# A change to a kernel

A Trainium2 kernel in raw Bass. Each change is traced through the code before it is run; then its result is given, and at the end why.

## The inputs

The reference program's inputs, by name, type and shape:

~~~text
x: float32 [8, 256, 128]
ctx_2048: float32 [8, 1601, 256]
mask_BxS2_if0: int32 [8, 1601]
mask_BxS2_ik0: int32 [8, 1601]
L0_attn_Wk: float32 [32, 128]
L0_attn_Wv: float32 [32, 128]
L0_attn_Wq: float32 [32, 128]
L0_attn_Wo: float32 [128, 32]
L0_attn_ckw: float32 [32, 4]
L0_attn_ckb: float32 [32]
L0_attn_cvw: float32 [32, 4]
L0_attn_cvb: float32 [32]
L0_attn_cqw: float32 [32, 4]
L0_attn_cqb: float32 [32]
L0_attn_mW1: float32 [32, 32]
L0_attn_mW2: float32 [32, 32]
L0_attn_aW: float32 [32, 128]
L0_attn_ab: float32 [32]
L0_attn_eW: float32 [32, 128]
L0_attn_eb: float32 [32]
L0_attn_tW: float32 [32, 128]
L0_attn_tb: float32 [32]
L0_attn_norm_g: float32 [128]
L0_attn_gW: float32 [128, 128]
L0_attn_gb: float32 [128]
L0_xattn_W_in: float32 [128, 128]
L0_xattn_b_in: float32 [128]
L0_xattn_g_res: float32 [128]
L0_xattn_g_init: float32 [256]
L0_ffn_Wr: float32 [128, 64]
L0_ffn_br: float32 [64]
L0_ffn_Wup: float32 [64, 128, 32]
L0_ffn_bup: float32 [64, 32]
L0_ffn_Wgate: float32 [64, 128, 32]
L0_ffn_bgate: float32 [64, 32]
L0_ffn_Wdown: float32 [64, 32, 128]
L0_ffn_bdown: float32 [64, 128]
L1_attn_W_qkv: float32 [128, 384]
L1_attn_b_qkv: float32 [384]
L1_attn_W_out: float32 [128, 128]
L1_attn_b_out: float32 [128]
L1_xattn_Wq: float32 [128, 1024]
L1_xattn_Wkv: float32 [256, 2048]
L1_xattn_null_kv: float32 [2, 64]
L1_xattn_Wout: float32 [1024, 128]
L1_xattn_ln_scale: float32 [128]
L1_xattn_ln_bias: float32 [128]
L1_ffn_router_w: float32 [128, 16]
L1_ffn_router_b: float32 [16]
L1_ffn_w_gate: float32 [16, 128, 176]
L1_ffn_w_up: float32 [16, 128, 176]
L1_ffn_w_down: float32 [16, 176, 128]
L1_ffn_sw_gate: float32 [128, 176]
L1_ffn_sw_up: float32 [128, 176]
L1_ffn_sw_down: float32 [176, 128]
L2_attn_wq0: float32 [128, 128]
L2_attn_wq1: float32 [128, 128]
L2_attn_wk0: float32 [128, 128]
L2_attn_wk1: float32 [128, 128]
L2_attn_wv: float32 [128, 128]
L2_attn_wo: float32 [128, 128]
L2_attn_l0: float32 [8]
L2_attn_l1: float32 [8]
L2_attn_l2: float32 [8]
L2_attn_l3: float32 [8]
L2_attn_ln_w: float32 [16, 8]
L2_attn_ln_b: float32 [16, 8]
L2_xattn_b: float32 [1]
L2_ffn_slot_init: float32 [64, 128]
L2_ffn_w1: float32 [256, 64]
L2_ffn_b1: float32 [64]
L2_ffn_w2: float32 [64, 64]
L2_ffn_b2: float32 [64]
L2_ffn_tau: float32 [1]
L2_ffn_Wih: float32 [384, 128]
L2_ffn_Whh: float32 [384, 128]
L2_ffn_bih: float32 [384]
L2_ffn_bhh: float32 [384]
L2_ffn_wq: float32 [128, 32]
L2_ffn_bq: float32 [32]
L2_ffn_wk: float32 [128, 32]
L2_ffn_bk: float32 [32]
L2_ffn_wv: float32 [128, 128]
L2_ffn_bv: float32 [128]
L2_ffn_ln_g: float32 [128]
L2_ffn_ln_b: float32 [128]
L2_ffn_wvp: float32 [128, 128]
L2_ffn_bvp: float32 [128]
L2_ffn_wo: float32 [128, 128]
L2_ffn_bo: float32 [128]
L3_attn_W_attn: float32 [128, 384]
L3_attn_b_attn: float32 [384]
L3_attn_W_proj: float32 [128, 128]
L3_attn_b_proj: float32 [128]
L3_xattn_w_qkv: float32 [384, 128]
L3_xattn_w_proj: float32 [128, 128]
L3_xattn_b_proj: float32 [128]
L3_ffn_w_gate: float32 [384, 128]
L3_ffn_w_up: float32 [384, 128]
L3_ffn_w_down: float32 [128, 384]
~~~

## The kernel

This version passes the check below. Parts that the changes do not touch are left out, as marked.

~~~python
from contextlib import ExitStack
import concourse.bass as bass
from concourse import mybir
F32 = mybir.dt.float32
BF16 = mybir.dt.bfloat16
I32 = mybir.dt.int32
ALU = mybir.AluOpType
ACT = mybir.ActivationFunctionType
AX = mybir.AxisListType
P = 128
B = 8
S = 256
D = 128
T = B * S
NT = T // P
BT = S // P
BANK = 512
SC = 1601
CD = 256
# ... lines 20 to 22 left out
class Chain:
    def __init__(self, eng, sem):
        self.eng, self.sem, self.n = eng, sem, 0
    def __call__(self, ins):
        self.n += 1
        ins.then_inc(self.sem, 1)
        self.eng.wait_ge(self.sem, self.n)
class Env:
    def __init__(self, nc, dram, ctx):
        self.nc, self.dram = nc, dram
        self.ctx_parts = None
        self.x_tok = ctx.enter_context(nc.sbuf_tensor("x_tok", [P, NT, D], F32))
        self.x_feat = ctx.enter_context(nc.sbuf_tensor("x_feat", [P, T], F32))
        self.branch = ctx.enter_context(nc.sbuf_tensor("branch", [P, NT, D], F32))
        self.ident = ctx.enter_context(nc.sbuf_tensor("ident", [P, P], F32))
        self.ps = ctx.enter_context(nc.psum_tensor("ps", [P, 8, BANK], F32))
        self.arena = ctx.enter_context(nc.sbuf_tensor("arena", [P, ARENA], F32))
        self.top = 0
# ... lines 41 to 60 left out
    def __init__(self, tile, pieces):
        self.tile, self.at = tile, {}
        col = 0
        for name, rows, cols in pieces:
            self.at[name] = (rows, col, cols)
            col += cols
# ... lines 67 to 72 left out
    def __init__(self, env, ctx, name):
        self.env, self.nc, self.ctx, self.name = env, env.nc, ctx, name
        self.sems = []
        ctx.callback(self.clear)
    def sb(self, name, shape, dt=F32):
        self.ctx.callback(self.env.release, self.env.top)
        return self.env.take(shape, dt)
    def sem(self, name):
        self.sems.append(self.nc.alloc_semaphore(f"{self.name}_{name}"))
        return self.sems[-1]
# ... lines 83 to 89 left out
    x_tok, x_feat, ident, ps = env.x_tok, env.x_feat, env.ident, env.ps
    with ExitStack() as ctx:
        st = Stage(env, ctx, "load")
# ... lines 93 to 112 left out
    x_tok, x_feat, branch, ident, ps = env.x_tok, env.x_feat, env.branch, env.ident, env.ps
    with ExitStack() as ctx:
        st = Stage(env, ctx, name)
# ... lines 116 to 119 left out
        dve_own, moments_ready, std_ready = st.sem("dve_own"), st.sem("moments_ready"), st.sem("std_ready")
# ... lines 121 to 163 left out
LAYOUT = {}
STAGE_FUNCS = {}
EXTRA = {}
HM = 32
CH = 64
NCH = S // CH
# ... lines 170 to 192 left out
    ps, x_feat = env.ps, env.x_feat
    W = m["W"]
    with ExitStack() as ctx:
        st = Stage(env, ctx, "mem_in")
# ... lines 197 to 201 left out
        loaded, proj_ready, gate_in = st.sem("loaded"), st.sem("proj_ready"), st.sem("gate_in")
# ... lines 203 to 205 left out
        dve_own, act_own = st.sem("dve_own"), st.sem("act_own")
# ... lines 207 to 302 left out
    ps = env.ps
    W = m["W"]
    last = c == NCH - 1
    cut = lambda name: m[name][:, :].rearrange("p (b c t) -> p b c t", c=NCH, t=CH)[:, :, c, :]
    kT, v2T, qT, qA, qB, A, Bc = (cut(n) for n in ("kT", "v2T", "qT", "qA", "qB", "A", "Bc"))
    M, R, E = cut("M"), cut("R"), cut("E")
    bank = lambda n, rows=HM, w=CH: ps[0:rows, n, :].rearrange("p (b t) -> p b t", t=w)
    with ExitStack() as ctx:
        st = Stage(env, ctx, f"chunk{c}")
        feat = lambda n: st.sb(n, [HM, B, CH])
        sig, h0, tmp, dsilu, dp, da, h, hA, hB = (feat(n) for n in
                                                  ("sig", "h0", "tmp", "dsilu", "dp", "da", "h", "hA", "hB"))
# ... lines 315 to 329 left out
        dve_own = st.sem("dve_own")
        block = st.block()
        ident = env.ident
# ... lines 333 to 450 left out
    ps = env.ps
    W = m["W"]
    with ExitStack() as ctx:
        st = Stage(env, ctx, "mem_out")
# ... lines 455 to 458 left out
        dve_own = st.sem("dve_own")
# ... lines 460 to 494 left out
        st = Stage(env, ctx, "mem")
# ... lines 496 to 499 left out
        for n, low in (("M", "soft_a"), ("R", "soft_b")):
# ... lines 501 to 537 left out
    ps, x_feat, x_tok, branch = env.ps, env.x_feat, env.x_tok, env.branch
    with ExitStack() as ctx:
        st = Stage(env, ctx, "depool")
# ... lines 541 to 681 left out
GR = 64
# ... lines 683 to 706 left out
    nc, ps, x_feat, ident = env.nc, env.ps, env.x_feat, env.ident
    W = e["W"]
    with ExitStack() as ctx:
        st = Stage(env, ctx, "rank")
        prob = st.sb("prob", [P, NT, E0])
# ... lines 712 to 875 left out
    ps, x_feat, ident, branch = env.ps, env.x_feat, env.ident, env.branch
    W = e["W"]
    with ExitStack() as ctx:
        st = Stage(env, ctx, "mlp0")
# ... lines 880 to 945 left out
        st = Stage(env, ctx, "exp0")
# ... lines 947 to 971 left out
    ps, x_feat, ident, branch = env.ps, env.x_feat, env.ident, env.branch
    with ExitStack() as ctx:
        st = Stage(env, ctx, "linatt")
# ... lines 975 to 1095 left out
    ps, x_feat, ident = env.ps, env.x_feat, env.ident
    with ExitStack() as ctx:
        st = Stage(env, ctx, "route")
        buf = lambda n: st.sb(n, [P, NT, E1])
        prob, rest, eq, seen, m1, both, weight = (buf(n) for n in
                                                  ("prob", "rest", "eq", "seen", "m1", "both", "weight"))
        by_e, run = st.sb("by_e", [P, E1 * NT]), st.sb("run", [P, E1 * NT])
# ... lines 1103 to 1171 left out
    ps, x_feat, ident, branch = env.ps, env.x_feat, env.ident, env.branch
# ... lines 1173 to 1179 left out
        st = Stage(env, ctx, "mlp1")
# ... lines 1181 to 1260 left out
    def __init__(self, st, nk, tiles, vd, q_of, k_of, v_of, out_of, unroll, head_col=None, stack=None, values=None):
        self.rows = stack or P
        self.values = values
        self.unroll = unroll
        self.env, self.nc, self.ps = st.env, st.nc, st.env.ps
        self.nk, self.tiles, self.vd = nk, tiles, vd
        self.q_of, self.k_of, self.v_of, self.head_col, self.out_of = q_of, k_of, v_of, head_col, out_of
        self.groups = [tiles[i:i + 4] for i in range(0, len(tiles), 4)]
        assert len(self.groups) == 4 and nk <= SCORE_BANKS * BANK
        self.qm = st.sb("qm", [self.rows, 2, P], BF16 if stack else F32)
        self.nmax = st.sb("nmax", [P, 2, 2])
        self.nmall = st.sb("nmall", [P, 2])
        self.rsum = st.sb("rsum", [P, 2, 2])
        self.rall = st.sb("rall", [P, 2])
        self.rinv = st.sb("rinv", [P, 2])
        self.prob = st.sb("prob", [P, 2, nk])
        self.oT = st.sb("oT", [vd, 2, P])
        self.probT = [st.sb(f"probT{k}", [P, 4 * P]) for k in range(2)]
        self.qm_ready, self.s_ready, self.halves_max = st.sem("qm_ready"), st.sem("s_ready"), st.sem("halves_max")
        self.max_ready, self.exp_done, self.t_ready = st.sem("max_ready"), st.sem("exp_done"), st.sem("t_ready")
        self.even_copied, self.odd_copied = st.sem("even_copied"), st.sem("odd_copied")
        self.even_used, self.odd_used, self.o_read = st.sem("even_used"), st.sem("odd_used"), st.sem("o_read")
        self.oT_ready, self.back_turned = st.sem("oT_ready"), st.sem("back_turned")
# ... lines 1284 to 1290 left out
        qt = k % 2
# ... lines 1292 to 1297 left out
    def pe_scores(self, pe, u, k, c):
        qt = k % 2
        if c == 0:
            pe.wait_ge(self.qm_ready, u + 1)
        pe.wait_ge(self.exp_done, 2 * u + c + 1)
        lo, hi = self.half(c)
        for c0 in range(lo, hi, BANK):
            c1 = min(c0 + BANK, hi)
            ins = pe.matmul(self.flat[:, c0:c1], self.qm[:, qt, :], self.k_of(u, k, c0, c1), start=True,
                            stop=True)
        ins.then_inc(self.s_ready, 1)
    def pe_turn(self, pe, u, k, g):
        qt = k % 2
# ... lines 1311 to 1313 left out
        for i, (c, rows) in enumerate(self.groups[g]):
# ... lines 1315 to 1317 left out
    def pe_values(self, pe, u, k, g):
        pe.wait_ge(self.even_copied if g % 2 == 0 else self.odd_copied, 2 * u + g // 2 + 2)
        if g == 0:
            pe.wait_ge(self.oT_ready, u + 3)
            if self.values is not None and k % 2 == 0:
                pe.wait_ge(self.values.ready, u // 2 + 1)
        for i, (c, rows) in enumerate(self.groups[g]):
            t = 4 * g + i
            ins = pe.matmul(self.ps[0:self.vd, 6, 0:P], self.v_of(u, k, t, rows),
                            self.probT[g % 2][0:rows, i * P:(i + 1) * P],
                            start=(t == 0), stop=(t == len(self.tiles) - 1))
        ins.then_inc(self.even_used if g % 2 == 0 else self.odd_used, 1)
# ... lines 1330 to 1332 left out
    def pe_back(self, pe, k):
        pe.transpose(self.ps[:, 7, 0:self.vd], self.oT[:, k % 2, :], self.env.ident[0:self.vd, 0:self.vd]
                     ).then_inc(self.back_turned, 1)
    def pe_rest(self, pe, u, k, ahead, before=True):
# ... lines 1337 to 1354 left out
        qt = k % 2
# ... lines 1356 to 1364 left out
        spans = []
        for i, (c, rows) in enumerate(self.groups[g]):
# ... lines 1367 to 1370 left out
        for a, b, rows in spans:
# ... lines 1372 to 1383 left out
        qt = k % 2
        dve.wait_ge(self.s_ready, 2 * u + c + 5)
        lo, hi = self.half(c)
# ... lines 1387 to 1395 left out
        qt = k % 2
# ... lines 1397 to 1405 left out
    def dve_out(self, dve, u, k):
        qt = k % 2
        dve.wait_ge(self.back_turned, u + 1)
        dve.tensor_scalar(self.out_of(u, k), self.ps[:, 7, 0:self.vd], self.rinv[:, qt:qt + 1], None, ALU.mult
                          ).then_inc(self.o_read, 1)
# ... lines 1411 to 1416 left out
    def run_pool(self, pool, heads, new_head=None):
        self.start_pool(pool)
        def body(i, first):
            for j in range(self.unroll):
                if new_head:
                    new_head(i * self.unroll + j, j)
                for qt in range(2):
                    self.pool_unit(pool, 2 * (i * self.unroll + j) + qt, 2 * j + qt)
                if self.values is not None:
                    self.values.copy(pool, i * self.unroll + j, j, self)
        self.bodies(pool, heads, body, False)
    def run_pe(self, pe, heads, new_head=None):
# ... lines 1429 to 1444 left out
    def run_act(self, act, heads, new_head=None):
# ... lines 1446 to 1463 left out
    def run_dve(self, dve, heads, new_head=None):
# ... lines 1465 to 1492 left out
class HeadValues:
    def __init__(self, st, att_tiles, vd, v, heads, n_full, rest):
        self.v, self.vd, self.heads, self.n_full, self.rest = v, vd, heads, n_full, rest
        self.slots = [st.sb(f"vh{k}", [P, att_tiles, vd]) for k in range(2)]
        self.ready = st.sem("vh_ready")
    def of(self, u, k, t, rows):
        return self.slots[k // 2 % 2][0:rows, t, :]
    def copy(self, pool, h, j, att):
        pool.wait_ge(att.oT_ready, 2 * h + 1)
        src = self.v[:, bass.ds(h // self.heads % 2, 1), :, bass.ds(h % self.heads * self.vd, self.vd)]
        src = src.rearrange("p o t d -> p (o t) d")
        slot = self.slots[j % 2]
        ins = None
        for t0, t1, rows in spans_of(self.n_full, self.rest, self.slots[0].shape[1]):
            ins = pool.tensor_copy(slot[0:rows, t0:t1, :], src[0:rows, t0:t1, :])
        ins.then_inc(self.ready, 1)
def spans_of(n_full, rest, n):
    out = [(0, n_full, P), (n_full, n_full + 1, rest)]
    if n > n_full + 1:
        out.append((n_full + 1, n, P))
    return out
PARTS = 3
TERMS = ((0, 0), (1, 0), (0, 1), (2, 0), (1, 1), (0, 2))
GROUP = 8
def split_to_dram(env, name, chunks, rows, cols, stores, source=None, load=None):
    with ExitStack() as ctx:
        st = Stage(env, ctx, name)
        held = st.sb("held", [rows, 2, cols]) if load else None
        rest = st.sb("rest", [rows, 2, cols])
        part = st.sb("part", [rows, 2, PARTS, cols], BF16)
        high_ready, rest_ready, mid_ready, low_ready = (st.sem(n) for n in
                                                        ("high_ready", "rest_ready", "mid_ready", "low_ready"))
        loaded = [st.sem("loaded_even"), st.sem("loaded_odd")]
# ... lines 1526 to 1529 left out
        def _(sp):
            def fetch(i):
                if load and i < chunks:
                    if i >= 2:
                        sp.wait_ge(rest_ready, i - 1)
                    sp.dma_start(held[:, i % 2, :], load(i)).then_inc(loaded[i % 2], 16)
            fetch(0)
            for i in range(chunks):
                fetch(i + 1)
                for n, ready in enumerate((high_ready, mid_ready, low_ready)):
                    sp.wait_ge(ready, i + 1)
                    sp.dma_start(stores(i, n), part[:, i % 2, n, :]).then_inc(stored[i % 2], 16)
            for n in range(min(chunks, 2)):
                sp.wait_ge(stored[n], 48 * ((chunks - n + 1) // 2))
        @block.scalar
        def _(act):
            for i in range(chunks):
                if load:
                    act.wait_ge(loaded[i % 2], 16 * (i // 2 + 1))
                if i >= 2:
                    act.wait_ge(stored[i % 2], 48 * (i // 2))
                act.activation(part[:, i % 2, 0, :], x_of(i), ACT.Copy).then_inc(high_ready, 1)
                act.wait_ge(rest_ready, i + 1)
                act.activation(part[:, i % 2, 1, :], rest[:, i % 2, :], ACT.Copy).then_inc(mid_ready, 1)
        @block.vector
        def _(dve):
            for i in range(chunks):
# ... lines 1557 to 1559 left out
                dve.tensor_tensor(rest[:, i % 2, :], x_of(i), part[:, i % 2, 0, :], ALU.subtract).then_inc(rest_ready, 1)
                dve.wait_ge(mid_ready, i + 1)
                dve.tensor_tensor(part[:, i % 2, 2, :], rest[:, i % 2, :], part[:, i % 2, 1, :], ALU.subtract
                                  ).then_inc(low_ready, 1)
def split_context(env):
    if env.ctx_parts is not None:
        return
    env.ctx_parts = env.nc.dram_tensor("ctx_parts", (PARTS, B, D, SC), BF16, kind="Internal").ap()
    split_to_dram(env, "split_ctx", B, D, SC, lambda i, n: env.ctx_parts[n, i, :, :],
                  load=lambda i: env.dram["ctx_feat"][i, 0:D, :])
# ... lines 1570 to 1575 stand in the diff
WEIGHTS[7] = [("b", B, 1)]
def layout7(i, np):
    return {"b": np.broadcast_to(np.asarray(i["L2_xattn_b"]), (B, 1))}
LAYOUT[7] = layout7
CTX_BOTH = {"ctx": lambda i, np: np.asarray(i["ctx_2048"]),
            "ctx_feat": lambda i, np: np.asarray(i["ctx_2048"]).transpose(0, 2, 1)}
EXTRA[7] = {**CTX_BOTH, "key_mask": lambda i, np: np.asarray(i["mask_BxS2_ik0"])}
def stage7(env):
    nc, branch, x_feat = env.nc, env.branch, env.x_feat
    mask_parts = nc.dram_tensor("mask_parts", (PARTS, B, SC), BF16, kind="Internal").ap()
    q_parts = nc.dram_tensor("memory_q_parts", (PARTS, D, T), BF16, kind="Internal").ap()
    split_context(env)
    with ExitStack() as ctx:
        st = Stage(env, ctx, "memory_mask")
        W = Pack(st.sb("w", [P, slab_cols(WEIGHTS[7])]), WEIGHTS[7])
        mask_i = st.sb("mask_i", [B, SC], I32)
        mask = st.sb("mask", [B, SC])
        scaled = st.sb("scaled", [P, T])
        with ExitStack() as inner:
            sm = Stage(env, inner, "memory_term")
            loaded, own = sm.sem("loaded"), sm.sem("own")
            block = sm.block()
            @block.sync
            def _(sp):
                sp.dma_start(W.tile[:, :], env.dram["w7"]).then_inc(loaded, 16)
                sp.dma_start(mask_i[:, :], env.dram["key_mask"]).then_inc(loaded, 16)
            @block.vector
            def _(dve):
                link = Chain(dve, own)
                dve.wait_ge(loaded, 32)
                link(dve.tensor_copy(mask[:, :], mask_i[:, :]))
                link(dve.tensor_scalar(mask[:, :], mask[:, :], -1.0, 1.0, ALU.mult, ALU.add))
                dve.tensor_scalar(mask[:, :], mask[:, :], MASKED, W("b"), ALU.mult, ALU.add)
                dve.tensor_scalar(scaled[:, :], x_feat[:, :], HD2 ** -0.5, None, ALU.mult)
# ... lines 1610 to 1670 stand in the diff
INNER = 2 * HP * HW
KN = SC + 1
PAIRW = 5 * P
WEIGHTS[4] = [("pairs", P, HP * PAIRW), ("half_scale", P, 2), ("null_k", P, 1), ("null_v", P, P),
              ("wout", P, HP * D), ("ln_scale", P, D), ("ln_bias", P, D)]
def layout4(i, np):
    a = lambda n: np.asarray(i["L1_xattn_" + n])
    rep = lambda v: np.broadcast_to(v, (P, v.shape[-1]))
    wk, wv = a("Wkv")[:, 0:INNER].reshape(2, P, HP, P), a("Wkv")[:, INNER:].reshape(2, P, HP, P)
    pairs = np.stack([a("Wq").reshape(P, HP, P), wk[0], wk[1], wv[0], wv[1]], 2).reshape(P, HP * PAIRW)
    half = (np.arange(P)[:, None] // HW == np.arange(2)[None, :])
    return {"pairs": pairs, "half_scale": np.where(half, np.float32(HW ** -0.5), np.float32(0)),
# ... lines 1683 to 1687 left out
def wide_output(env, W, o):
    ps, branch, ident = env.ps, env.branch, env.ident
    with ExitStack() as ctx:
        st = Stage(env, ctx, "wide_out")
        oT = [st.sb(f"oT{k}", [P, HP * P]) for k in range(2)]
# ... lines 1693 to 1695 left out
        moments_ready, std_ready, dve_own = st.sem("moments_ready"), st.sem("std_ready"), st.sem("dve_own")
# ... lines 1697 to 1717 left out
        def _(act):
            for t in range(NT):
# ... lines 1720 to 1722 left out
                act.activation(oT[t % 2][:, :], ps[:, 2 * (t % 2):2 * (t % 2) + 2, :].rearrange("p n c -> p (n c)"),
                               ACT.Copy).then_inc(copied, 1)
# ... lines 1725 to 1747 left out
def stage4(env):
    ps, branch, x_feat = env.ps, env.branch, env.x_feat
    with ExitStack() as ctx:
        st = Stage(env, ctx, "wide")
# ... lines 1752 to 1754 left out
        tiles = key_tiles([KN])
        full = SC // P
        rest = SC - full * P
        with ExitStack() as inner:
            sa = Stage(env, inner, "wide_att")
# ... lines 1760 to 1768 left out
            att = LongAttention(
                sa, KN, tiles, HW,
                q_of=lambda u, k: q[:, k // 4, (k % 2) * P:(k % 2 + 1) * P],
# ... lines 1772 to 1797 left out
                def new_head(h, j):
                    if j % 2 == 0:
                        g = h // 2
                        pool.wait_ge(proj_done, g + 1)
                        pool.tensor_copy(wp[:, :], W("pairs")[:, bass.ds(g % HP * PAIRW, PAIRW)]
                                         ).then_inc(wp_ready, 1)
                        pool.wait_ge(even_out, EVEN * g + 1)
# ... lines 1805 to 1860 left out
                def new_head(h, j):
                    if j % 2 == 0:
                        take(act, h // 2, j, 1, lambda a, b: act.activation(a, b, ACT.Copy))
# ... lines 1864 to 1869 left out
                def new_head(h, j):
                    if j % 2 == 0:
                        take(dve, h // 2, j, 0, lambda a, b: dve.tensor_copy(a, b))
# ... lines 1873 to 1875 left out
SL = 64
# ... lines 1877 to 2137 left out
KX = SC + S
# ... lines 2139 to 2145 left out
def project_qkv(env, name, W, w_tile, w_dram, q, k, v, bias=None, scale=1.0):
    ps, x_feat = env.ps, env.x_feat
    with ExitStack() as ctx:
        st = Stage(env, ctx, name)
        loaded, q_ready, k_ready, v_ready, q_read = (st.sem(n) for n in
# ... lines 2151 to 2154 left out
        def _(sp):
            sp.dma_start(w_tile[:, :], w_dram).then_inc(loaded, 16)
        @block.tensor
        def _(pe):
            pe.wait_ge(loaded, 16)
            for w, base, sem in (("wq", 0, q_ready), ("wk", 4, k_ready)):
# ... lines 2161 to 2167 left out
            ins.then_inc(v_ready, 1)
        @block.scalar
        def _(act):
# ... lines 2171 to 2173 left out
            else:
                act.activation(q, flat(0), ACT.Copy, scale=scale).then_inc(q_read, 1)
        @block.vector
        def _(dve):
# ... lines 2178 to 2182 left out
            dve.wait_ge(v_ready, 1)
            got = ps[:, 0:4, :].rearrange("p n (t d) -> p (n t) d", d=D)
# ... lines 2185 to 2188 left out
def project_out(env, name, w_out, bias):
    ps, branch, ident = env.ps, env.branch, env.ident
    with ExitStack() as ctx:
# ... lines 2192 to 2208 left out
        def _(act):
            for g in range(4):
                act.wait_ge(turned, g + 1)
                act.activation(feat[:, g * BANK:(g + 1) * BANK], ps[:, g, :], ACT.Copy).then_inc(copied, 1)
        @block.vector
        def _(dve):
            dve.wait_ge(out_ready, 1)
            got = ps[:, 4:8, :].rearrange("p n (t d) -> p (n t) d", d=D)
            if bias is None:
                dve.tensor_copy(branch[:, :, :], got)
            else:
                dve.tensor_tensor(branch[:, :, :], got, bias[:, None, :].to_broadcast([P, NT, D]), ALU.add)
def stage10(env):
    nc, branch = env.nc, env.branch
    q_parts = nc.dram_tensor("crossself_q_parts", (PARTS, D, T), BF16, kind="Internal").ap()
    own_parts = nc.dram_tensor("crossself_k_parts", (PARTS, D, T), BF16, kind="Internal").ap()
    split_context(env)
    with ExitStack() as ctx:
# ... lines 2227 to 2229 left out
        v_own = st.sb("v_own", [P, NT, D])
        with ExitStack() as inner:
            sq = Stage(env, inner, "crossself_keys")
            q, k_own = sq.sb("q", [P, T]), sq.sb("k_own", [P, T])
            project_qkv(env, "crossself_qkv", W, wt[:, :], env.dram["w10"], q[:, :], k_own[:, :], v_own[:, :, :],
                        scale=HD3 ** -0.5)
            both = (q, k_own)
            split_to_dram(env, "split_own", 2, P, T, lambda i, n: (q_parts, own_parts)[i][n],
# ... lines 2238 to 2305 stand in the diff
HDS = D // HS
SPANS = ((0, P), (P, 3 * P))
BLOCKS = ((0, 0), (1, 0), (1, 1))
class ShortAttention:
    def __init__(self, st, sets, q_of, k_of, v, head_mask, add_terms, finish):
        self.env, self.ps, self.sets = st.env, st.env.ps, sets
        self.q_of, self.k_of, self.v, self.head_mask, self.add_terms, self.finish = (q_of, k_of, v, head_mask,
                                                                                     add_terms, finish)
        self.before_queries = None
        self.unroll = 4 * sets
        self.heads = B * HS
        self.qm = st.sb("qm", [P, 4, S])
        self.nmax = st.sb("nmax", [P, 2, 2])
        self.rsum = st.sb("rsum", [P, 4, sets, 2])
        self.prob = st.sb("prob", [P, 2, 3 * P])
        self.probT = st.sb("probT", [P, 2, 3 * P])
        self.qm_ready, self.s_ready, self.max_ready = st.sem("qm_ready"), st.sem("s_ready"), st.sem("max_ready")
        self.exp_done, self.t_ready, self.copied = st.sem("exp_done"), st.sem("t_ready"), st.sem("copied")
        self.pv_done, self.o_read, self.dve_own = st.sem("pv_done"), st.sem("o_read"), st.sem("dve_own")
    def place(self, u):
        return u // self.sets // HS, u // self.sets % HS
    def rounds(self, eng, step):
        for k in range(self.unroll):
            step(k, k, k)
        with eng.Fori(1, self.heads * self.sets // self.unroll) as i:
            for k in range(self.unroll):
                step(i * self.unroll + k, k, self.unroll)
    def run_pool(self, pool):
        pool.sem_inc(self.s_ready, 4)
        def step(u, k, before):
            b, h = self.place(u)
            pool.wait_ge(self.s_ready, u + 1)
            if self.before_queries:
                self.before_queries(pool, u, k)
            pool.tensor_tensor(self.qm[:, k % 4, :], self.q_of(k % self.sets)[:, bass.ds(b * S, S)],
                               self.head_mask[:, bass.ds(h, 1)].to_broadcast([P, S]), ALU.mult
                               ).then_inc(self.qm_ready, 1)
        self.rounds(pool, step)
    def pe_scores(self, pe, u, k):
        b, h = self.place(u)
        pe.wait_ge(self.qm_ready, u + 1)
        pe.wait_ge(self.exp_done, u + 1)
        self.add_terms(pe, k, self.ps[:, k % 2, 0:3 * P])
        for qt, (lo, hi) in enumerate(SPANS):
            ins = pe.matmul(self.ps[:, k % 2, lo:hi], self.qm[:, k % 4, qt * P:(qt + 1) * P],
                            self.k_of(k % self.sets)[:, bass.ds(b * S, hi - lo)], start=False, stop=qt == 1)
        ins.then_inc(self.s_ready, 1)
    def pe_turn(self, pe, u, k):
        pe.wait_ge(self.exp_done, u + 3)
# ... lines 2355 to 2359 left out
    def pe_values(self, pe, u, k):
        b, h = self.place(u)
        st, j = k % self.sets, k // self.sets
        pe.wait_ge(self.copied, u + 3)
        if st == 0:
            pe.wait_ge(self.o_read, u // self.sets + 3)
        for n, (qt, kt) in enumerate(BLOCKS):
            ins = pe.matmul(self.ps[:, 4 + j % 2, (2 * st + qt) * HDS:(2 * st + qt + 1) * HDS],
                            self.probT[:, k % 2, n * P:(n + 1) * P],
                            self.v[:, bass.ds(b * BT + kt, 1), bass.ds(h * HDS, HDS)],
                            start=(kt == 0), stop=(kt == qt))
        ins.then_inc(self.pv_done, 1)
    def run_pe(self, pe):
        def step(u, k, before):
            self.pe_scores(pe, u, k)
            if before >= 2:
                self.pe_turn(pe, u - 2, (k - 2) % self.unroll)
            if before >= 3:
                self.pe_values(pe, u - 3, (k - 3) % self.unroll)
        self.rounds(pe, step)
        n = self.heads * self.sets
        self.pe_turn(pe, n - 2, self.unroll - 2)
        self.pe_values(pe, n - 3, self.unroll - 3)
        self.pe_turn(pe, n - 1, self.unroll - 1)
        self.pe_values(pe, n - 2, self.unroll - 2)
        self.pe_values(pe, n - 1, self.unroll - 1)
    def run_act(self, act):
        act.sem_inc(self.exp_done, 2)
        def step(u, k, before):
            st, j = k % self.sets, k // self.sets
            act.wait_ge(self.max_ready, u + 1)
            act.wait_ge(self.t_ready, u + 1)
            if st == 0:
                act.wait_ge(self.o_read, u // self.sets + 1)
            for qt, (lo, hi) in enumerate(SPANS):
                ins = act.activation(self.prob[:, k % 2, lo:hi], self.ps[:, k % 2, lo:hi], ACT.Exp,
                                     bias=self.nmax[:, k % 2, qt:qt + 1], accum_out=self.rsum[:, j, st, qt:qt + 1])
            ins.then_inc(self.exp_done, 1)
        self.rounds(act, step)
    def run_dve(self, dve):
# ... lines 2400 to 2648 left out
FI = 384
FT = FI // P
# ... lines 2651 to 2799 left out
~~~

## The check

Each version is built for the chip and then run in the instruction-level simulator with its race detector on. The run must end, and the outputs must be finite and agree with the reference within bounds. A version can fail by a data race, a semaphore race, a deadlock, NaN or inf, wrong values, a read of memory that it has not written, or a refusal by the build. The simulator fills memory that was never written with NaN and refuses most reads of bytes that still belong to an earlier tile. The race detector takes semaphore waits and drains, with what follows from them, as order. Queue order serves between TensorE's matmuls and transposes, except in the row-tile case below; on another engine it does not order a compute instruction's write after an earlier compute instruction's read, whatever the distance. It also counts as data races, when nothing orders them, two engines on one PSUM bank and 32-partition quadrant, reads included; two matmuls from different row tiles of one tiling mode into one bank and quadrant; and two Pool instructions in which different Q7 cores both read or both write the same 16 partitions, the cores being counted from each operand's start partition. A wait on an engine's compute instruction covers its earlier compute instructions. Most reads of SBUF or PSUM bytes last written under another tensor's name are refused, padding included.

## Change 1, to the kernel above

~~~diff
--- before.py
+++ after.py
@@ -1570,6 +1570,242 @@
 def load_stack(sp, sem, dst, hd, side, source):
     for r, pair in enumerate(TERMS):
         sp.dma_start(dst[r * hd:(r + 1) * hd], source(pair[side]).rearrange("(h d) s -> d h s", d=hd)).then_inc(sem, 16)
+def load_lane(sp, sem, dst, hd, side, source):
+    for r, pair in enumerate(TERMS):
+        sp.dma_start(dst[r * hd:(r + 1) * hd], source(pair[side])).then_inc(sem, 16)
+class KeyMajorAttention:
+    def __init__(self, st, heads, hd, rows, lanes, tiles, nk, out_of):
+        self.env, self.nc, self.ps = st.env, st.nc, st.env.ps
+        self.heads, self.hd, self.rows, self.lanes, self.tiles, self.nk, self.out_of = (heads, hd, rows, lanes, tiles,
+                                                                                       nk, out_of)
+        self.steps = len(tiles)
+        self.per_batch = heads // 4
+        self.groups = B * self.per_batch
+        self.pairs = 16
+        self.lead = 8
+        self.moves = lanes
+        cut = [nk * n // 4 for n in range(5)]
+        self.chunks = list(zip(cut[:-1], cut[1:]))
+        self.slots = heads // lanes
+        self.kst = st.sb("kst", [P, 2, self.slots, nk], BF16)
+        self.qst = st.sb("qst", [P, 2, self.slots, S], BF16)
+        self.v = st.sb("v", [P, 2, self.steps, D])
+        self.vh = st.sb("vh", [P, 2, self.steps, heads, hd + 1])
+        self.prob = st.sb("prob", [P, 3, 4 * S])
+        self.oT = st.sb("oT", [P, S])
+        self.part_max = st.sb("part_max", [P, 2, 8, 4])
+        self.nmax = st.sb("nmax", [P, 8])
+        self.left = st.sb("left", [P, 8])
+        self.parts = st.sb("parts", [P, 24], BF16)
+        self.max_rows = st.sb("max_rows", [32, P], BF16)
+        self.rsum = st.sb("rsum", [P, 2, 4])
+        names = ("ones_ready", "v_loaded", "v_ready", "stacks_loaded", "s_ready", "s_free", "split_ready", "turned_max",
+                 "rows_ready", "max_loaded", "st_ready", "exp_done", "pv_done", "o_copied", "back_turned", "out_done",
+                 "bank_clear", "dve_own", "pool_own")
+        self.sem = {n: st.sem(n) for n in names}
+        self.ident_h = st.sb("ident_h", [P, P], BF16)
+    def base(self, h):
+        return 64 * (h % 2) if self.lanes == 2 else 0
+    def slot(self, h):
+        return h // self.lanes
+    def place(self, g):
+        return g // self.per_batch, g % self.per_batch * 4
+    def pairs_by(self, u):
+        return min(self.groups * self.pairs, self.pairs + self.lead + u * self.pairs // self.steps)
+    def turn_step(self, g):
+        return g * self.steps - self.lead + 3
+    def run_pool(self, pool, spans):
+        s = self.sem
+        low = 32 if self.lanes == 2 else 96
+        link = Chain(pool, s["pool_own"])
+        for base in range(0, P, P // self.lanes):
+            link(pool.memset(self.kst[base + low:base + low + 32, :, :, :], 1.0))
+            link(pool.memset(self.qst[base + low:base + low + 32, :, :, :], 1.0))
+        pool.memset(self.vh[:, :, :, :, self.hd:self.hd + 1], 1.0).then_inc(s["ones_ready"], 1)
+        pool.wait_ge(s["ones_ready"], 1)
+        for b in range(B):
+            pool.wait_ge(s["v_loaded"], (b + 1) * self.v_loads * 16)
+            if b >= 2:
+                pool.wait_ge(s["pv_done"], (b - 1) * self.per_batch * self.steps)
+            for t0, t1, rows in spans:
+                ins = pool.tensor_copy(self.vh[0:rows, b % 2, t0:t1, :, 0:self.hd],
+                                       self.v[0:rows, b % 2, t0:t1, :].rearrange("p t (h d) -> p t h d", d=self.hd))
+            ins.then_inc(s["v_ready"], 1)
+    def pe_pair(self, pe, n):
+        s = self.sem
+        g, k = n // self.pairs, n % self.pairs
+        b, h0 = self.place(g)
+        if k == 0 and h0 == 0:
+            pe.wait_ge(s["stacks_loaded"], (b + 1) * self.loads * 16)
+        if n:
+            pe.wait_ge(s["s_free"], n)
+        pair, qt, c = k // 8, k // 4 % 2, k % 4
+        lo, hi = self.chunks[c]
+        for e in range(2):
+            h = h0 + 2 * pair + e
+            r0, r1 = self.base(h), self.base(h) + self.rows
+            ins = pe.matmul(self.ps[:, 4 + e, 0:hi - lo], self.qst[r0:r1, b % 2, self.slot(h), qt * P:(qt + 1) * P],
+                            self.kst[r0:r1, b % 2, self.slot(h), lo:hi], start=True, stop=True)
+        ins.then_inc(s["s_ready"], 1)
+    def pe_turn_max(self, pe, g):
+        s = self.sem
+        pe.wait_ge(s["split_ready"], g + 1)
+        if g >= 2:
+            pe.wait_ge(s["out_done"], g - 1)
+        pe.matmul(self.ps[0:24, 7, 0:P], self.parts[:, :], self.ident_h[:, :], start=True, stop=True
+                  ).then_inc(s["turned_max"], 1)
+    def pe_scores(self, pe, u):
+        s = self.sem
+        g, t = u // self.steps, u % self.steps
+        b, h0 = self.place(g)
+        c, rows = self.tiles[t]
+        if t == 0:
+            pe.wait_ge(s["max_loaded"], (g + 1) * self.moves * 16)
+        if u >= 2:
+            pe.wait_ge(s["exp_done"], u - 1)
+        for k in range(4):
+            h = h0 + k
+            r0, r1 = self.base(h), self.base(h) + self.rows + PARTS
+            ins = pe.matmul(self.ps[0:rows, 2 * (u % 2) + k % 2, k // 2 * S:(k // 2 + 1) * S],
+                            self.kst[r0:r1, b % 2, self.slot(h), c:c + rows], self.qst[r0:r1, b % 2, self.slot(h), :],
+                            start=True, stop=True)
+        ins.then_inc(s["st_ready"], 1)
+    def pe_values(self, pe, u):
+        s = self.sem
+        g, t = u // self.steps, u % self.steps
+        b, h0 = self.place(g)
+        rows = self.tiles[t][1]
+        pe.wait_ge(s["exp_done"], u + 1)
+        if t == 0:
+            if h0 == 0:
+                pe.wait_ge(s["v_ready"], b + 1)
+            if g == 0:
+                pe.wait_ge(s["bank_clear"], 1)
+            else:
+                pe.wait_ge(s["o_copied"], g)
+        for k in range(4):
+            ins = pe.matmul(self.ps[32 * k:32 * k + self.hd + 1, 6, 0:S], self.vh[0:rows, b % 2, t, h0 + k, :],
+                            self.prob[0:rows, u % 3, k % 2 * 2 * S + k // 2 * S:k % 2 * 2 * S + k // 2 * S + S],
+                            start=(t == 0), stop=(t == self.steps - 1))
+        ins.then_inc(s["pv_done"], 1)
+    def pe_back(self, pe, g):
+        s = self.sem
+        pe.wait_ge(s["o_copied"], g + 1)
+        pe.wait_ge(s["rows_ready"], min(self.groups, g + 2))
+        for qt in range(2):
+            ins = pe.transpose(self.ps[:, 7, P + qt * P:2 * P + qt * P], self.oT[:, qt * P:(qt + 1) * P],
+                               self.env.ident[:, :])
+        ins.then_inc(s["back_turned"], 1)
+    def run_pe(self, pe):
+        total = self.groups * self.steps
+        turns = {self.turn_step(g): g for g in range(1, self.groups)}
+        backs = {(g + 1) * self.steps + 2: g for g in range(self.groups - 1)}
+        for n in range(self.pairs):
+            self.pe_pair(pe, n)
+        self.pe_turn_max(pe, 0)
+        for n in range(self.pairs, self.pairs_by(0)):
+            self.pe_pair(pe, n)
+        for u in range(total):
+            self.pe_scores(pe, u)
+            for n in range(self.pairs_by(u), self.pairs_by(u + 1)):
+                self.pe_pair(pe, n)
+            if u:
+                self.pe_values(pe, u - 1)
+            if u in turns:
+                self.pe_turn_max(pe, turns[u])
+            if u in backs:
+                self.pe_back(pe, backs[u])
+        self.pe_values(pe, total - 1)
+        self.pe_back(pe, self.groups - 1)
+    def act_rows(self, act, g):
+        s = self.sem
+        act.wait_ge(s["turned_max"], g + 1)
+        if g:
+            act.wait_ge(s["max_loaded"], g * self.moves * 16)
+        act.activation(self.max_rows[0:24, :], self.ps[0:24, 7, 0:P], ACT.Copy).then_inc(s["rows_ready"], 1)
+        act.wait_ge(s["rows_ready"], g + 1)
+        b, h0 = self.place(g)
+        per = 24 // self.lanes
+        for e in range(self.lanes):
+            r0 = self.base(e) + self.rows
+            act.dma_start(self.qst[r0:r0 + PARTS, b % 2, self.slot(h0):self.slot(h0) + 4 // self.lanes, :],
+                          self.max_rows[e * per:(e + 1) * per, :]).then_inc(s["max_loaded"], 16)
+    def act_take(self, act, g):
+        s = self.sem
+        act.wait_ge(s["pv_done"], (g + 1) * self.steps)
+        if g:
+            act.wait_ge(s["back_turned"], g)
+        act.activation(self.oT[:, :], self.ps[:, 6, 0:S], ACT.Copy).then_inc(s["o_copied"], 1)
+    def run_act(self, act):
+        s = self.sem
+        total = self.groups * self.steps
+        turns = {self.turn_step(g): g for g in range(1, self.groups)}
+        self.act_rows(act, 0)
+        for u in range(total):
+            act.wait_ge(s["st_ready"], u + 1)
+            if u >= 3:
+                act.wait_ge(s["pv_done"], u - 2)
+            rows = self.tiles[u % self.steps][1]
+            act.activation(self.prob[0:rows, u % 3, :], self.ps[0:rows, 2 * (u % 2):2 * (u % 2) + 2, :].rearrange(
+                "p n c -> p (n c)"), ACT.Exp).then_inc(s["exp_done"], 1)
+            if u and u % self.steps == 0:
+                self.act_take(act, u // self.steps - 1)
+            if u in turns:
+                self.act_rows(act, turns[u])
+        self.act_take(act, self.groups - 1)
+    def dve_pair(self, dve, n):
+        s = self.sem
+        g, k = n // self.pairs, n % self.pairs
+        pair, qt, c = k // 8, k // 4 % 2, k % 4
+        lo, hi = self.chunks[c]
+        order = "p (e s q) c -> p e s q c" if self.lanes == 2 else "p (s e q) c -> p e s q c"
+        dst = self.part_max[:, g % 2, :, :].rearrange(order, e=2, s=2, q=2)[:, :, pair, qt, c]
+        dve.wait_ge(s["s_ready"], n + 1)
+        dve.tensor_reduce(dst, self.ps[:, 4:6, 0:hi - lo], AX.X, ALU.max).then_inc(s["s_free"], 1)
+    def dve_split(self, dve, link, g):
+        s = self.sem
+        dve.wait_ge(s["s_free"], (g + 1) * self.pairs)
+        link(dve.tensor_reduce(self.nmax[:, :], self.part_max[:, g % 2, :, :], AX.X, ALU.max, negate=True))
+        if g:
+            dve.wait_ge(s["turned_max"], g)
+        order = "p (e n x) -> p n e x" if self.lanes == 2 else "p (n e x) -> p n e x"
+        part = self.parts[:, :].rearrange(order, n=PARTS, e=2)
+        by_e = lambda t: t[:, :].rearrange("p (e x) -> p e x", e=2)
+        link(dve.tensor_copy(part[:, 0, :, :], by_e(self.nmax)))
+        link(dve.tensor_tensor(by_e(self.left), by_e(self.nmax), part[:, 0, :, :], ALU.subtract))
+        link(dve.tensor_copy(part[:, 1, :, :], by_e(self.left)))
+        dve.tensor_tensor(part[:, 2, :, :], by_e(self.left), part[:, 1, :, :], ALU.subtract
+                          ).then_inc(s["split_ready"], 1)
+        dve.wait_ge(s["split_ready"], g + 1)
+    def dve_out(self, dve, link, g):
+        s = self.sem
+        b, h0 = self.place(g)
+        dve.wait_ge(s["back_turned"], g + 1)
+        got = self.ps[:, 7, P:3 * P].rearrange("p (q h d) -> p q h d", q=2, h=4)
+        link(dve.reciprocal(self.rsum[:, :, :], got[:, :, :, self.hd]))
+        dve.tensor_tensor(self.out_of(b, h0).rearrange("p q (h d) -> p q h d", d=self.hd), got[:, :, :, 0:self.hd],
+                          self.rsum[:, :, :, None].to_broadcast([P, 2, 4, self.hd]), ALU.mult
+                          ).then_inc(s["out_done"], 1)
+    def run_dve(self, dve):
+        s = self.sem
+        link = Chain(dve, s["dve_own"])
+        dve.tensor_copy(self.ident_h[:, :], self.env.ident[:, :])
+        dve.memset(self.ps[:, 6, :], 0.0).then_inc(s["bank_clear"], 1)
+        dve.wait_ge(s["bank_clear"], 1)
+        total = self.groups * self.steps
+        backs = {(g + 1) * self.steps + 3: g for g in range(self.groups - 1)}
+        for n in range(self.pairs_by(0)):
+            self.dve_pair(dve, n)
+            if n % self.pairs == self.pairs - 1:
+                self.dve_split(dve, link, n // self.pairs)
+        for u in range(total):
+            for n in range(self.pairs_by(u), self.pairs_by(u + 1)):
+                self.dve_pair(dve, n)
+                if n % self.pairs == self.pairs - 1:
+                    self.dve_split(dve, link, n // self.pairs)
+            if u in backs:
+                self.dve_out(dve, link, backs[u])
+        self.dve_out(dve, link, self.groups - 1)
 H2 = 8
 HD2 = D // H2
 MASKED = -1e30
@@ -1610,61 +1846,50 @@
         split_to_dram(env, "split_mask", 1, B, SC, lambda i, n: mask_parts[n], source=lambda i: mask[:, :])
         split_to_dram(env, "split_q2", 1, P, T, lambda i, n: q_parts[n], source=lambda i: scaled[:, :])
     tiles = key_tiles([SC])
-    stack = len(TERMS) * HD2 + PARTS
+    full = SC // P
+    rest = SC - full * P
     with ExitStack() as inner:
         sa = Stage(env, inner, "memory_att")
-        kst = sa.sb("kst", [stack, 2 * GROUP, SC], BF16)
-        qst = sa.sb("qst", [stack, 2 * GROUP, S], BF16)
-        v = sa.sb("v", [P, 2, len(tiles), D])
-        loaded, stacks_loaded, ones_ready = sa.sem("loaded"), sa.sem("stacks_loaded"), sa.sem("ones_ready")
-        vh = HeadValues(sa, len(tiles), HD2, v, H2, SC // P, SC % P)
-        att = LongAttention(
-            sa, SC, tiles, HD2,
-            q_of=lambda u, k: qst[:, bass.ds(u // 2 % (2 * GROUP), 1), k % 2 * P:(k % 2 + 1) * P],
-            k_of=lambda u, k, c0, c1: kst[:, bass.ds(u // 2 % (2 * GROUP), 1), c0:c1],
-            v_of=vh.of,
-            out_of=lambda u, k: branch[:, bass.ds(u // 2 // H2 * BT + k % 2, 1), bass.ds(u // 2 % H2 * HD2, HD2)],
-            unroll=2, stack=stack, values=vh)
+        terms = len(TERMS) * HD2
+        att = KeyMajorAttention(
+            sa, H2, HD2, terms + PARTS, 1, tiles, SC,
+            out_of=lambda b, h0: branch[:, b * BT:(b + 1) * BT, h0 * HD2:(h0 + 4) * HD2])
+        s = att.sem
+        att.loads, att.v_loads = 2 * len(TERMS) + 1, 2
         block = sa.block()
-        full = SC // P
-        rest = SC - full * P
-        LOADS = 2 * len(TERMS) + 1
         @block.sync
         def _(sp):
+            def fetch(b):
+                if b:
+                    sp.wait_ge(s["stacks_loaded"], b * att.loads * 16)
+                    sp.wait_ge(s["v_loaded"], b * att.v_loads * 16)
+                if b >= 2:
+                    sp.wait_ge(s["st_ready"], (b - 1) * att.per_batch * att.steps)
+                    sp.wait_ge(s["v_ready"], b - 1)
+                n = b % 2
+                load_stack(sp, s["stacks_loaded"], att.qst[:, n, :, :], HD2, 0, lambda k: q_parts[k, :, b * S:(b + 1) * S])
+                load_stack(sp, s["stacks_loaded"], att.kst[:, n, :, :], HD2, 1, lambda k: env.ctx_parts[k, b])
+                sp.dma_start(att.kst[terms:terms + PARTS, n, :, :],
+                             mask_parts[:, b, None, :].to_broadcast([PARTS, H2, SC])).then_inc(s["stacks_loaded"], 16)
+                src = env.dram["ctx"][b, :, D:CD]
+                sp.dma_start(att.v[:, n, 0:full, :], src[0:full * P, :].rearrange("(t p) d -> p t d", p=P)
+                             ).then_inc(s["v_loaded"], 16)
+                sp.dma_start(att.v[0:rest, n, full, :], src[full * P:SC, :]).then_inc(s["v_loaded"], 16)
+            sp.wait_ge(s["ones_ready"], 1)
             for b in range(B):
-                heads = slice(b % 2 * GROUP, (b % 2 + 1) * GROUP)
-                if b:
-                    sp.wait_ge(loaded, b * 32)
-                    sp.wait_ge(stacks_loaded, b * LOADS * 16)
-                if b >= 2:
-                    sp.wait_ge(att.o_read, (b - 1) * H2 * 2 + 4)
-                load_stack(sp, stacks_loaded, qst[:, heads, :], HD2, 0, lambda n: q_parts[n, :, b * S:(b + 1) * S])
-                load_stack(sp, stacks_loaded, kst[:, heads, :], HD2, 1, lambda n: env.ctx_parts[n, b])
-                sp.dma_start(kst[stack - PARTS:stack, heads, :],
-                             mask_parts[:, b, None, :].to_broadcast([PARTS, GROUP, SC])).then_inc(stacks_loaded, 16)
-                src = env.dram["ctx"][b, :, D:CD]
-                sp.dma_start(v[:, b % 2, 0:full, :], src[0:full * P, :].rearrange("(t p) d -> p t d", p=P)
-                             ).then_inc(loaded, 16)
-                sp.dma_start(v[0:rest, b % 2, full, :], src[full * P:SC, :]).then_inc(loaded, 16)
+                fetch(b)
         @block.gpsimd
         def _(pool):
-            pool.memset(qst[stack - PARTS:stack, :, :], 1.0).then_inc(ones_ready, 1)
-            pool.wait_ge(ones_ready, 1)
-            def new_head(h, j):
-                pool.wait_ge(loaded, (h // H2) * 32 + 32)
-                pool.wait_ge(stacks_loaded, (h // H2) * LOADS * 16 + LOADS * 16)
-            att.run_pool(pool, B * H2, new_head)
+            att.run_pool(pool, spans_of(full, rest, len(tiles)))
         @block.tensor
         def _(pe):
-            def new_head(h, j):
-                pe.wait_ge(stacks_loaded, (h // H2) * LOADS * 16 + LOADS * 16)
-            att.run_pe(pe, B * H2, new_head)
+            att.run_pe(pe)
         @block.scalar
         def _(act):
-            att.run_act(act, B * H2)
+            att.run_act(act)
         @block.vector
         def _(dve):
-            att.run_dve(dve, B * H2)
+            att.run_dve(dve)
 STAGE_FUNCS[7] = stage7
 HW = 64
 HP = 8
@@ -2238,68 +2463,56 @@
                           source=lambda i: both[i][:, :])
         tiles = key_tiles([SC, S])
         own = len(tiles) - BT
-        stack = len(TERMS) * HD3
+        full = SC // P
+        rest = SC - full * P
         with ExitStack() as inner:
             sa = Stage(env, inner, "crossself_att")
-            kst = sa.sb("kst", [stack, 2 * GROUP, KX], BF16)
-            qst = sa.sb("qst", [stack, 2 * GROUP, S], BF16)
-            v = sa.sb("v", [P, 2, len(tiles), D])
-            loaded, stacks_loaded = sa.sem("loaded"), sa.sem("stacks_loaded")
-            vh = HeadValues(sa, len(tiles), HD3, v, H3, SC // P, SC % P)
-            att = LongAttention(
-                sa, KX, tiles, HD3,
-                q_of=lambda u, k: qst[:, bass.ds(u // 2 % (2 * GROUP), 1), k % 2 * P:(k % 2 + 1) * P],
-                k_of=lambda u, k, c0, c1: kst[:, bass.ds(u // 2 % (2 * GROUP), 1), c0:c1],
-                v_of=vh.of,
-                out_of=lambda u, k: branch[:, bass.ds(u // 2 // H3 * BT + k % 2, 1), bass.ds(u // 2 % H3 * HD3, HD3)],
-                unroll=2, stack=stack, values=vh)
+            att = KeyMajorAttention(
+                sa, H3, HD3, len(TERMS) * HD3, 2, tiles, KX,
+                out_of=lambda b, h0: branch[:, b * BT:(b + 1) * BT, h0 * HD3:(h0 + 4) * HD3])
+            s = att.sem
+            att.loads, att.v_loads = 6 * len(TERMS), 3
             block = sa.block()
-            full = SC // P
-            rest = SC - full * P
-            LOADS = 3 * len(TERMS)
             @block.sync
             def _(sp):
-                for g in range(B * H3 // GROUP):
-                    b, side = g // 2, g % 2
-                    heads = slice(side * GROUP, (side + 1) * GROUP)
-                    features = slice(side * GROUP * HD3, (side + 1) * GROUP * HD3)
+                def fetch(b):
+                    if b:
+                        sp.wait_ge(s["stacks_loaded"], b * att.loads * 16)
+                        sp.wait_ge(s["v_loaded"], b * att.v_loads * 16)
+                    if b >= 2:
+                        sp.wait_ge(s["st_ready"], (b - 1) * att.per_batch * att.steps)
+                        sp.wait_ge(s["v_ready"], b - 1)
+                    n = b % 2
                     tokens = slice(b * S, (b + 1) * S)
-                    if side == 0:
-                        if b:
-                            sp.wait_ge(loaded, b * 48)
-                        if b >= 2:
-                            sp.wait_ge(att.o_read, (b - 1) * H3 * 2 + 4)
-                        src = env.dram["ctx"][b, :, D:CD]
-                        sp.dma_start(v[:, b % 2, 0:full, :], src[0:full * P, :].rearrange("(t p) d -> p t d", p=P)
-                                     ).then_inc(loaded, 16)
-                        sp.dma_start(v[0:rest, b % 2, full, :], src[full * P:SC, :]).then_inc(loaded, 16)
-                        sp.dma_start(v[:, b % 2, own:, :], v_own[:, b * BT:(b + 1) * BT, :]).then_inc(loaded, 16)
-                    if g:
-                        sp.wait_ge(stacks_loaded, g * LOADS * 16)
-                    if g >= 2:
-                        sp.wait_ge(att.s_ready, (g - 1) * GROUP * 4 + 4)
-                    load_stack(sp, stacks_loaded, qst[:, heads, :], HD3, 0, lambda n: q_parts[n, features, tokens])
-                    load_stack(sp, stacks_loaded, kst[:, heads, 0:SC], HD3, 1,
-                               lambda n: env.ctx_parts[n, b, features, :])
-                    load_stack(sp, stacks_loaded, kst[:, heads, SC:KX], HD3, 1,
-                               lambda n: own_parts[n, features, tokens])
+                    for e in range(2):
+                        rows = slice(64 * e, 64 * (e + 1))
+                        side = lambda t: t.rearrange("(s e d) t -> e s d t", e=2, d=HD3)[e].rearrange("s d t -> d s t")
+                        load_lane(sp, s["stacks_loaded"], att.qst[rows, n, :, :], HD3, 0,
+                                  lambda k: side(q_parts[k, :, tokens]))
+                        load_lane(sp, s["stacks_loaded"], att.kst[rows, n, :, 0:SC], HD3, 1,
+                                  lambda k: side(env.ctx_parts[k, b]))
+                        load_lane(sp, s["stacks_loaded"], att.kst[rows, n, :, SC:KX], HD3, 1,
+                                  lambda k: side(own_parts[k, :, tokens]))
+                    src = env.dram["ctx"][b, :, D:CD]
+                    sp.dma_start(att.v[:, n, 0:full, :], src[0:full * P, :].rearrange("(t p) d -> p t d", p=P)
+                                 ).then_inc(s["v_loaded"], 16)
+                    sp.dma_start(att.v[0:rest, n, full, :], src[full * P:SC, :]).then_inc(s["v_loaded"], 16)
+                    sp.dma_start(att.v[:, n, own:, :], v_own[:, b * BT:(b + 1) * BT, :]).then_inc(s["v_loaded"], 16)
+                sp.wait_ge(s["ones_ready"], 1)
+                for b in range(B):
+                    fetch(b)
             @block.gpsimd
             def _(pool):
-                def new_head(h, j):
-                    pool.wait_ge(loaded, (h // H3) * 48 + 48)
-                    pool.wait_ge(stacks_loaded, (h // GROUP) * LOADS * 16 + LOADS * 16)
-                att.run_pool(pool, B * H3, new_head)
+                att.run_pool(pool, spans_of(full, rest, len(tiles)))
             @block.tensor
             def _(pe):
-                def new_head(h, j):
-                    pe.wait_ge(stacks_loaded, (h // GROUP) * LOADS * 16 + LOADS * 16)
-                att.run_pe(pe, B * H3, new_head)
+                att.run_pe(pe)
             @block.scalar
             def _(act):
-                att.run_act(act, B * H3)
+                att.run_act(act)
             @block.vector
             def _(dve):
-                att.run_dve(dve, B * H3)
+                att.run_dve(dve)
         project_out(env, "crossself_out", W("wproj"), W("b_proj"))
 STAGE_FUNCS[10] = stage10
 HS = 16
~~~

### Trace

1. Inventory of the diff.
 - Hunk 1 adds `load_lane` and `KeyMajorAttention`. It uses `kst`, `qst`, `v`, `vh`, `prob`, `oT`, `part_max`, `nmax`, `left`, `parts`, `max_rows`, `rsum`, `ident_h`, 19 semaphores, and PSUM banks 0-3 (scores), 4-5 (max pairs), 6 (values), 7 (turned maxima in columns 0:128, turned output in 128:384).
 - Hunk 2 moves stage 7 to it, with one lane, 8 heads and hd 16. Its semaphores replace `loaded`, `stacks_loaded` and `o_read`.
 - Hunk 3 moves stage 10 to it, with two lanes at partitions 0 and 64, 16 heads, hd 8 and KX = 1857.

2. Loop sizes. `SC` = 1601 gives 12 full tiles and rest 65, so stage 7 has `steps` = 13, `per_batch` = 2, `groups` = 16 and total = 208. Stage 10 has 15 steps, `per_batch` = 4 and `groups` = 32. Chunks are at most 401 and 465 columns, under one bank.

3. Are all contracted rows written? In stage 7, terms = 96 and rows = 99. `kst[96:99]` holds the mask parts and `qst[96:99]` the memset ones. `kst[99:102]` holds ones and `qst[99:102]` the maxima, DMAed by `act_rows`. In stage 10, rows = 48, so the ones in `kst` sit at base+48 to base+50, inside the memset of base+32 to base+63. The loads that overwrite base+32 to base+47 come after `sp.wait_ge(s["ones_ready"], 1)`. Every row read has a writer.

4. Row tiles. In stage 10, heads alternate bases 0 and 64. `pe_pair` sends base 0 to bank 4 and base 64 to bank 5. `pe_scores` uses bank `2 * (u % 2) + k % 2`, so k = 0, 2 (base 0) take the even bank and k = 1, 3 the odd one. No bank receives two row tiles.

5. Bank 6. Four accumulations run at once, at partitions 0, 32, 64 and 96. The Trainium skill's PSUM page says a first matmul clears bits only over the bank times the quadrants it writes, so `start=(t == 0)` of one head does not disturb another. The rows between heads are zeroed by `dve.memset(self.ps[:, 6, :], 0.0)`, awaited through `bank_clear`, so `act_take` reads finite data.

6. Order of the maxima. In one lane `part_max` is indexed (pair, e, qt), which is head*2+qt, and `parts` column n*8+head*2+qt. The 24 turned rows of 128 then run in the order of a [3, 4, 256] destination. In two lanes (e, n, x) gives 12 rows per lane in the order of [3, 2, 256]. The counts 3072 and 1536 match. The two sides of this DMA differ in shape; the Trainium skill does not say whether a builder minds, so some risk of refusal stays.

7. Score and probability buffers. Scores of u wait for `exp_done` u-1, which covers exp u-2 on the same banks. The exp of u waits for `pv_done` u-2, which covers values u-3 on slot u%3. Pair n waits for `s_free` n. These all close.

8. Loads. `fetch(2)` in stage 7 waits for `st_ready` 26, so the scores of batch 0 are over. Pair 64, the first of batch 2, is issued near u = 31 to 33, after u = 25, so there is no cycle. Pool's `vh` copy for b = 2 waits for `pv_done` 26. `v` is refilled after `v_ready` b-1. `oT` is rewritten after `back_turned` g, and bank 6 is restarted after `o_copied` g.

9. Bank 7, first trips. PE order in stage 7 is turn 0, turn 1 at u = 8, back 0 at u = 15, turn 2 at u = 21, back 1 at u = 28. Does turn 1 overwrite the maxima of group 0 before ACT reads them? `pe_scores(0)` waits for `max_loaded` 16, and that DMA follows ACT's own wait on `rows_ready`, so the read is over. Back 0 waits for `rows_ready` 2, closing ACT's read of turn 1. Turn 2 waits for `out_done` 1, closing DVE's read of back 0.

10. Bank 7, middle trip. Back 5 writes columns 128:384 while `dve_out(4)` may be reading them. Before back 5 (u = 80) stands turn 6 (u = 73), whose wait is `out_done` 5, that is, outputs 0 to 4 complete. In general, back g is protected by the wait inside turn g+1.

11. Bank 7, last trip, `groups` = 16. `turns` is built from `range(1, self.groups)`, so the last turn is 15, at u = 190. Its wait is `out_done` 14, covering outputs 0 to 13. Back 14 is issued at u = 197. DVE then runs `dve_out(14)`: a reciprocal and a `tensor_tensor` reading `ps[:, 7, P:3 * P]`. The PE ends with `self.pe_values(pe, total - 1)` and `self.pe_back(pe, self.groups - 1)`, whose transposes write the same columns. There is no turn 16, so what makes the PE wait for output 14?

12. The waits of back 15 are `o_copied` 16 and `rows_ready` 16. `o_copied` 16 comes from ACT's `act_take(15)`, which waits for `pv_done` 208 and `back_turned` 15. These are PE increments; the second proves that back 14 was written, not that DVE has read it. `rows_ready` 16 comes from `act_rows(15)`, behind `turned_max` 16, behind `split_ready` 16. Could that DVE increment follow `dve_out(14)`? The last pair, 255, falls at about u = 187 (24 + 188*16//13 = 255, 24 + 189*16//13 = 256, so in the trip of u = 188), whereas `dve_out(14)` is at `(g + 1) * self.steps + 3` = 198. The split precedes the output on DVE, so it does not cover it.

13. Other PE waits on DVE after u = 198: `s_free` ended with the pairs, `bank_clear` was at the start, and `out_done` appears only in `pe_turn_max`. ACT waits on no DVE semaphore at all. Pool and SP finish without passing DVE progress on to the PE. Nothing therefore orders `dve_out(14)`'s reads before back 15's writes. The same holds in stage 10 for output 30 against back 31.

14. Remaining places. `parts` is rewritten after `turned_max` g. `max_rows` is rewritten after `max_loaded`. `ident_h` is written before the `bank_clear` and `split_ready` increments of the same engine. `dve_out` links the reciprocal before the multiply. PSUM outputs are fp32, and each DVE instruction has at most one PSUM tensor input. These close.

15. Weighing. The fault expected first is the unordered DVE read of bank 7 against the PE's final transposes in stage 7. In time the two are some ten steps apart, so values would probably be right, but a detector that takes only semaphore waits and drains, with what follows from them, as order here should report it on every schedule. A builder refusal over the reshaping DMA or over space is the lesser possibility. The forecast is a data race.

Verdict before the run: it fails with a data race (chance of passing: 10 in 100).

### Result

The version failed with a data race.

~~~text
PsumBankConflict: PSUM bank conflict (core 0): PE WRITE(ps) and the earlier DVE READ(ps) both use PSUM bank 7, partitions 0-31, and nothing orders them: the earlier instruction is DVE instruction #5582 and engine PE is only synchronized with DVE instructions through #5580.
Prior Instruction I-14468 : DVE TensorTensor wait:S[memory_att_dve_own]>=79 out=[dt.float32@branch_set+1792:[[2048, 128], [128, 2], [1, 64]]] in=[dt.float32@ps_set+3712:[[4096, 128], [32, 8], [1, 16]], dt.float32@arena_set+25204:[[41984, 128], [1, 8], [0, 16]]] op=AluOpType.mult  update:S[memory_att_out_done]++1
Current Instruction I-12950 :  PE Matmult wait:S[memory_att_rows_ready]>=16 out=[dt.float32@ps_set+3712:[[4096, 128], [1, 128]]] in=[dt.float32@ident_set:[[128, 128], [1, 128]], dt.float32@arena_set+24792:[[41984, 128], [1, 128]]] start_tensor_calc=True stop_tensor_calc=True is_transpose=True tile_size=(128, 128) tile_position=(0, 0) 
~~~

## Trying a fix

Steps 11 to 13 found this: DVE #5582 is the multiply of `dve_out(14)`, I-12950 the first transpose of back 15, and PE knows DVE only through #5580. `pe_back` itself must wait for the previous output, which covers both stages, since both share the class.

~~~diff
--- before.py
+++ after.py
@@ -1693,4 +1693,6 @@
         pe.wait_ge(s["o_copied"], g + 1)
         pe.wait_ge(s["rows_ready"], min(self.groups, g + 2))
+        if g:
+            pe.wait_ge(s["out_done"], g)
         for qt in range(2):
             ins = pe.transpose(self.ps[:, 7, P + qt * P:2 * P + qt * P], self.oT[:, qt * P:(qt + 1) * P],
~~~

Back 15 now waits for `out_done` 15, after `dve_out(14)`; `back_turned` then also orders the last rewrite of `rsum`. No cycle arises: that output needs only back 14 and pairs issued long before. Earlier backs repeat the count that turn g+1 already awaited. No space changes. Stage 10 gets the same order at output 30. The remaining risk is a second fault in stage 10's lanes or in values, not yet reported on, so a pass is likely but not sure. Chance of passing: 82 in 100.

The patched version passed the check.

The run confirms the patch in both stages together, neither tested alone; it was not run on a chip. The wait cures the fault: the last back now follows the last output but one. It gives up only their overlap. The forecast's "needs only back 14 and pairs issued long before" is incomplete: split 15 stands before that output on DVE and waits for `turned_max` 15, from turn 14, also earlier.

## Why change 1 failed

The deciding rule is the checker's: two engines on one PSUM bank and quadrant, reads included, need an order that semaphore waits or drains give. Before the last back, the wait inside the next turn supplied it. The Trainium skill's PSUM page says that the chip neither arbitrates nor stalls and that colliding reads mostly return wrong data. About ten steps lie between the two, so whether a chip would meet it is unclear.

The trace in hindsight. The trace's forecast was right. Step 11 decided it by running the last trip and finding no turn 16; steps 12 and 13 closed every other path from DVE to the PE.

Step 14 is false in saying that the remaining places close. `rsum` has one slot, and in the failing version nothing orders output 15's reciprocal, which rewrites it, after output 14's multiply, which reads it. DVE waits there for `back_turned` 16, and back 15 has no wait on output 14; earlier outputs are covered through the wait inside the turns. The message does not report this second race. The patched version closes it too, because back 15 now waits for output 14.

The failing run's build already settles step 6's doubt about the reshaping DMA and step 15's about space for stage 7, since it got through to the race check. The same pattern in stage 10, output 30 against back 31, is not in that run's message; the patched version has the wait there too, and passed.

To carry over. When a PSUM region's reuse is guarded only by a wait inside another, interleaved step, run the last trip by hand: if that step does not run again between the last read and the final write, that write has no wait on the last reader.
